# A change to a kernel

A Trainium2 kernel in Tile. Each change is traced through the code before it is run; then its result is given, and at the end why.

## The inputs

From the reference program:

~~~python
kernel_name = 'mk_gnn_resnorm_d4_gnn_r16_a76f2f'
~~~

The reference program's inputs, by name, type and shape:

~~~text
x: float32 [6250, 256]
src: int32 [100000]
dst: int32 [100000]
edge_attr_128: float32 [100000, 128]
edge_weight: float32 [100000]
L0_gnn_W: float32 [256, 256]
L0_gnn_b: float32 [256]
L1_gnn_W1: float32 [256, 256]
L1_gnn_b1: float32 [256]
L1_gnn_W2: float32 [256, 256]
L1_gnn_b2: float32 [256]
L1_gnn_eps: float32 []
L1_gnn_gamma: float32 [256]
L1_gnn_beta: float32 [256]
L2_gnn_eps: float32 [1]
L2_gnn_W1: float32 [256, 256]
L2_gnn_b1: float32 [256]
L2_gnn_g1: float32 [256]
L2_gnn_be1: float32 [256]
L2_gnn_W2: float32 [256, 256]
L2_gnn_b2: float32 [256]
L2_gnn_g2: float32 [256]
L2_gnn_be2: float32 [256]
L3_gnn_w_W: float32 [256, 256]
L3_gnn_w_b: float32 [256]
L3_gnn_ew_W: float32 [128, 256]
L3_gnn_ew_b: float32 [256]
L3_gnn_a_W: float32 [768, 1]
L3_gnn_a_b: float32 [1]
~~~

## The kernel

This version passes the check below. Parts that the changes do not touch are left out, as marked.

~~~python
import math
import concourse.bass as bass
import concourse.tile as tile
from concourse import mybir
from concourse.masks import make_identity
FT = mybir.dt.float32
I32 = mybir.dt.int32
AF = mybir.ActivationFunctionType
OP = mybir.AluOpType
AX = mybir.AxisListType
DVE = mybir.EngineType.DVE
PSUM = bass.MemoryType.PSUM
DRAM = bass.MemoryType.DRAM
P = 128
N = 6250
D = 256
DK = D // P
E = 100000
DE = 128
NB = -(-N // P)
EC = E // P
ET = E - P * EC
NCOL = EC + 1
REG = 16
T = -(-((E + 127 * NB) // P) // REG) * REG
TCH = -(-T // P)
GRP = 4
LN_EPS = 1e-5
SLOPE = 0.2
NEG = -1e30
IN_RANGE = "block numbers are clamped to 0..NB-1 on the chip"
F32R = mybir.dt.float32r
BF16 = mybir.dt.bfloat16
F16 = mybir.dt.float16
I16 = mybir.dt.int16
GT = -(-E // (P * P))
GF = E // (P * P)
STRETCHES = [(0, NCOL, 0, 17)]
# ... lines 39 to 45 stand in the diff
def _windows(rows):
    p = rows / N
    out = []
    for c0, c1, t0, n in STRETCHES:
        lo, hi = [], []
        for d in range(NB + 1):
            e = E * _below(d)
            past = min(max(e - c0 * P, 0.0), (c1 - c0) * P)
            sd = (past * p * (1 - p) + p * p * e * (1 - _below(d))) ** 0.5
            at = p * min(max(e - c0 * P, -1e9), 1e9)
            lo.append(0 if d == 0 else at - SURE * sd)
            hi.append(0 if d == 0 else at + SURE * sd)
        for t in range(n):
            ds = [d for d in range(NB) if lo[d] <= 128 * t + 127 and hi[d + 1] > 128 * t]
            out.append((ds[0], ds[-1] + 1) if ds else (NB - 1, NB))
    return out
def _d_tiles(b):
    p = _below(b + 1) - _below(b)
    return math.ceil((E * p + SURE * (E * p * (1 - p)) ** 0.5) / P)
WINDOWS = [_windows(min(P, N - b * P)) for b in range(NB)]
W_MAX = max(hi - lo for w in WINDOWS for lo, hi in w)
FIRST = 20
NA = NB - FIRST
D_TILES = [0] * H1 + [_d_tiles(b) for b in range(H1, NB)]
D_FIRST = [sum(D_TILES[:b]) for b in range(NB)]
D_ROOM = [E] * H1 + [P * t for t in D_TILES[H1:]]
TD = sum(D_TILES)
D_PAD = P * max(D_TILES)
W0 = 2 * D
W3 = D + 2
AWAY = -1e38
CHUNK = 6
PLACED = 192
NONE = N // 2
def _placed(c):
    p, q = (N - (NB - 1) * P) / N, P / N
    lo = p * c * P - 4 * (p * c * P) ** 0.5
    hi = q * (c + 1) * P + 4 * (q * (c + 1) * P) ** 0.5
    return max(0, math.floor(lo / P)), math.floor(hi / P) + 1
IN = [_placed(c) for c in range(PLACED)]
T_PLACED = max(hi for lo, hi in IN)
class Ctx:
    pass
def rows_of(b):
    return min(P, N - b * P)
def make_consts(k):
    nc, c = k.nc, k.const
    k.ident = c.tile([P, P], FT, name="ident")
    make_identity(nc, k.ident)
    k.iota_row = c.tile([P, P], FT, name="iota_row")
    nc.gpsimd.iota(k.iota_row, pattern=[[1, P]], base=0, channel_multiplier=0,
                   allow_small_or_imprecise_dtypes=True)
    k.iota_p = c.tile([P, 1], FT, name="iota_p")
    nc.gpsimd.iota(k.iota_p, pattern=[[0, 1]], base=0, channel_multiplier=1,
                   allow_small_or_imprecise_dtypes=True)
    k.eps = c.tile([P, 1], FT, name="eps")
    nc.vector.memset(k.eps, LN_EPS)
def bcast_row(k, pool, vec, n, name):
    t = pool.tile([P, n], FT, name=name)
    k.nc.sync.dma_start(t, bass.AP(tensor=vec.tensor, offset=vec.offset, ap=[[0, P], [1, n]]))
    return t
def column(k, pool, vec, n, name):
    t = pool.tile([P, n], FT, name=name)
    with k.nc.allow_non_contiguous_dma(reason="a bias vector"):
        k.nc.sync.dma_start(t, bass.AP(tensor=vec.tensor, offset=vec.offset, ap=[[1, P], [P, n]]))
    return t
def weight(k, pool, w, rows, cols, name):
    t = pool.tile([P, rows // P, cols], FT, name=name)
    k.nc.sync.dma_start(t, w.rearrange("(c p) m -> p c m", p=P))
    return t
def load_edges(k, pool, vec, dt, name, pad):
    t = pool.tile([P, NCOL], dt, name=name)
    k.nc.vector.memset(t, pad)
    k.nc.sync.dma_start(t[:, :EC], vec[0:P * EC].rearrange("(p c) -> p c", p=P))
    k.nc.sync.dma_start(t[:ET, EC:], vec[P * EC:E].rearrange("(p o) -> p o", o=1))
# ... lines 121 to 132 left out
    before = k.psum.tile([P, NB], FT, name="ps_a")
    nc.tensor.matmul(before, k.upper, cnt, start=True, stop=True)
# ... lines 135 to 188 left out
def edge_scores(k, pool, attr, ew_w, ew_b, a_w, out):
    nc = k.nc
    w = weight(k, pool, ew_w, DE, D, "ew_w")
# ... lines 192 to 194 left out
    def chunk(at, n_e, cols, dst):
# ... lines 196 to 219 left out
        nc.scalar.copy(dst, pt[:n_e, :cols])
# ... lines 221 to 223 left out
        at = pool.tile([P, step, DE], FT, name="at", bufs=3)
        nc.sync.dma_start(at[:, :n, :], full[:, c0:c0 + n, :])
        chunk(at, P, n, out[:, c0:c0 + n])
    at = pool.tile([P, step, DE], FT, name="at", bufs=3)
    nc.sync.dma_start(at[:ET, 0, :], attr[P * EC:E, :])
    chunk(at, ET, 1, out[:ET, EC:NCOL])
def blocks_of(k, bt_row, t0):
    _, v = k.nc.values_load_multi_w_load_instructions(
# ... lines 232 to 234 left out
def aggregate(k, table, width, idx, loc, scale, bt_row, prepare=None):
    nc = k.nc
    nc.vector.memset(k.acc, 0.0)
    with k.tc.tile_pool(name="gather", bufs=1) as pool:
        for t0 in range(0, T, REG):
            blk = blocks_of(k, bt_row, t0)
            if prepare is not None:
                prepare(t0, blk)
            for t in range(t0, t0 + REG):
# ... lines 244 to 248 left out
                if scale is None:
# ... lines 250 to 255 left out
                a = k.acc[:, bass.ds(blk[t - t0], 1), :width]
# ... lines 257 to 267 left out
def transposed(k, dst, src):
    pt = k.psum.tile([P, DK, P], FT, name="ps_a")
    for j in range(DK):
        k.nc.tensor.transpose(pt[:, j, :], src[:, j * P:(j + 1) * P], k.ident)
    k.nc.scalar.copy(dst, pt)
# ... lines 273 to 286 left out
def groups():
    for b0 in range(0, NB, GRP):
        yield b0, min(GRP, NB - b0)
def linear_table(k, pool, w, b, table):
    nc = k.nc
    w_raw = weight(k, pool, w, D, D, "w_raw")
    w_t = pool.tile([P, DK, D], FT, name="w_t")
    for o in range(DK):
        transposed(k, w_t[:, :, o * P:(o + 1) * P], w_raw[:, o, :])
# ... lines 296 to 304 left out
def finish_l0(k, pool, table):
    for b in range(NB):
        y = pool.tile([P, D], FT, name="y0", bufs=3)
        k.nc.vector.tensor_add(y, k.x[:, b, :], k.acc[:, b, :D])
        layernorm(k, pool, k.x[:, b, :], y)
        store_block(k, table, b, k.x[:, b, :])
def finish_l1(k, pool, a, table):
    nc = k.nc
    w1 = weight(k, pool, a["L1_gnn_W1"], D, D, "w1")
    w2 = weight(k, pool, a["L1_gnn_W2"], D, D, "w2")
# ... lines 315 to 319 left out
    for b0, n in groups():
        z_t = pool.tile([P, DK, GRP * P], FT, name="z_t", bufs=2)
        for i in range(n):
            z = pool.tile([P, D], FT, name="z1", bufs=3)
            nc.vector.scalar_tensor_tensor(z, k.x[:, b0 + i, :], eps1, k.acc[:, b0 + i, :D],
                                           op0=OP.mult, op1=OP.add)
            transposed(k, z_t[:, :, i * P:(i + 1) * P], z)
        y_t = pool.tile([P, DK, GRP * P], FT, name="y_t", bufs=2)
        for o in range(DK):
            py = k.psum.tile([P, GRP * P], FT, name="ps_b")
            times_t(k, py[:, :n * P], w1, z_t[:, :, :n * P], o)
# ... lines 331 to 357 left out
def finish_l2(k, pool, a):
    nc = k.nc
    w1 = weight(k, pool, a["L2_gnn_W1"], D, D, "w1")
    w2 = weight(k, pool, a["L2_gnn_W2"], D, D, "w2")
# ... lines 362 to 367 left out
    def linear(c, b0, n, w, rhs_t, bias, stats):
        valid = min(N, (b0 + n) * P) - b0 * P
        for o in range(DK):
            py = k.psum.tile([P, GRP * P], FT, name="ps_b")
# ... lines 372 to 375 left out
    def normed(b0, n, scale, shift):
        y_t = pool.tile([P, DK, GRP * P], FT, name="y_t", bufs=2)
# ... lines 378 to 381 left out
    for c, (b0, n) in enumerate(groups()):
        h_t = pool.tile([P, DK, GRP * P], FT, name="z_t", bufs=2)
        for i in range(n):
            h = pool.tile([P, D], FT, name="z1", bufs=3)
            nc.vector.scalar_tensor_tensor(h, k.x[:, b0 + i, :], eps1, k.acc[:, b0 + i, :D],
# ... lines 387 to 390 left out
    for c, (b0, n) in enumerate(groups()):
        linear(c, b0, n, w2, normed(b0, n, scale, shift), b2, st[1])
    scale, shift = batchnorm(k, pool, st[1], g2, be2, "2")
    for b0, n in groups():
# ... lines 395 to 403 left out
def rows_everywhere(k, dst, src):
    for b0, n in groups():
        pb = k.psum.tile([P, GRP * P], FT, name="ps_a")
# ... lines 407 to 409 left out
        k.nc.scalar.copy(dst[:, b0 * P:(b0 + n) * P], pb[:, :n * P])
def attention_nodes(k, pool, a, table, sj_table, si):
    nc = k.nc
    w = weight(k, pool, a["L3_gnn_w_W"], D, D, "w1")
# ... lines 414 to 423 left out
        z = pool.tile([P, D], FT, name="z1", bufs=3)
# ... lines 425 to 474 left out
def finish_l3(k, pool, out):
    nc = k.nc
    for b in range(NB):
        x = k.x[:, b, :]
        rs = pool.tile([P, 1], FT, name="rs", bufs=3)
        nc.vector.tensor_scalar(rs, k.acc[:, b, D:], 1e-30, None, op0=OP.max)
        nc.vector.reciprocal(rs, rs)
        o = pool.tile([P, D], FT, name="o3", bufs=3)
        nc.vector.tensor_scalar(o, k.acc[:, b, :D], rs, None, op0=OP.mult)
# ... lines 484 to 495 left out
    at = shift + GF * P * P
# ... lines 497 to 499 left out
def to_columns(k, psum, dst, src):
    for g0 in range(0, GT, 4):
# ... lines 502 to 506 left out
        k.nc.scalar.copy(dst[:, g0 * P:g0 * P + w], pt[:, :w])
class Slots:
# ... lines 509 to 518 left out
        self.before = pool.tile([P, P], F16, name="before")
        nc.vector.tensor_scalar(self.before, k.iota_row, k.iota_p, None, op0=OP.is_gt)
# ... lines 521 to 541 left out
    def counts(self, oh):
        nc, rows = self.k.nc, self.ROWS
        self.cnt = [self.psum.tile([P, 512], FT, name="ps_rk", bufs=3) for _ in range(2)]
# ... lines 545 to 570 left out
        nc.tensor.matmul(rk, self.before, oh, start=True, stop=False)
# ... lines 572 to 587 left out
class Scores:
    STEP = 12
    def __init__(self, k, pool, psum, attr, ew_w, ew_b, a_w, out, ready):
# ... lines 591 to 596 left out
        with k.tc.tile_pool(name="score_in", bufs=1) as tmp:
# ... lines 598 to 624 left out
        self.at, self.a_t = {}, {}
# ... lines 626 to 628 left out
        at = self.at[c] = self.pool.tile([P, self.STEP, DE], FT, name="at", bufs=2)
# ... lines 630 to 635 left out
    def turn(self, pool, i):
        c0, n, n_e = self.units[i]
        at, off = (self.at[EC], 0) if c0 == EC else (self.at[c0 // self.STEP * self.STEP], c0 % self.STEP)
# ... lines 639 to 643 left out
        self.k.nc.scalar.copy(a_t[:, :w_all], pa[:, :w_all])
# ... lines 645 to 676 left out
class Placed:
    def __init__(self, k, pool, psum, slots, rec, out):
# ... lines 679 to 681 left out
        self.at = pool.tile([P, PLACED], FT, name="place")
# ... lines 683 to 693 left out
        self.acc, self.rhs = {}, {}
    def halves(self, f, c0, c1):
        x, hi, lo = self.rec[:, c0:c1, f], self.v[:, c0:c1, f], self.v[:, c0:c1, f + 2]
        self.k.nc.scalar.copy(hi, x)
# ... lines 698 to 707 left out
        slot = []
# ... lines 709 to 714 left out
    def use(self, c0):
        nc = self.k.nc
        rhs, slot = self.rhs.pop(c0)
        for j in range(4):
            lo, hi = IN[c0 + j]
            for t in range(lo, hi):
                cols = [c for c, (l, h) in enumerate(IN) if l <= t < h]
                if c0 + j == cols[0]:
                    self.acc[t] = self.psum.tile([P, NB, 6], FT, name="ps_rk", bufs=3)
                nc.tensor.matmul(self.acc[t].rearrange("p b f -> p (b f)"), slot[j][:, (t - lo) * P:(t - lo + 1) * P],
                                 rhs[:, j, :, :].rearrange("p b f -> p (b f)"), start=(c0 + j == cols[0]),
                                 stop=(c0 + j == cols[-1]))
                if c0 + j == cols[-1]:
                    acc = self.acc.pop(t)
                    nc.scalar.copy(self.out[:, :, t, :], acc[:, :, 0:4])
                    nc.vector.tensor_add(self.out[:, :, t, 2:], self.out[:, :, t, 2:], acc[:, :, 4:6])
# ... lines 731 to 745 left out
def halves(k, hi, lo, x):
    k.nc.scalar.copy(hi.bitcast(F32R), x)
    k.nc.vector.tensor_sub(lo.bitcast(F32R), x, hi)
def load_block(k, pool, table, b, name="xb", bufs=3):
    t = pool.tile([P, D], FT, name=name, bufs=bufs)
    n = rows_of(b)
    if n < P:
        k.nc.vector.memset(t, 0.0)
    k.nc.sync.dma_start(t[:n, :], table[b * P:b * P + n, :])
    return t
# ... lines 756 to 777 left out
def most_pairs(d0, d1):
# ... lines 779 to 785 left out
    every = [count(d) for d in range(0, H1, 4)]
    return max(n for n, _ in every), max(n for _, n in every)
class Pairs:
    def __init__(self, k, pool, b, d0, d1, loc, rel):
        self.b, self.d0, self.d1 = b, d0, d1
        self.tiles = [t for t in range(S_TILES) if WINDOWS[b][t][0] < d1 and WINDOWS[b][t][1] > d0]
# ... lines 792 to 800 left out
        self.at, o = {}, 0
# ... lines 802 to 827 left out
        self.at, o = [], 0
# ... lines 829 to 833 left out
        assert all(self.of(d) for d in blocks)
# ... lines 835 to 837 left out
def by_source(k, pool, psum, hot, h, table, width, idx, loc, rel, load, finish, scale=None):
    nc = k.nc
    near = [Near(b, h) for b in range(NB)]
    units = [(b, q) for b in range(NB) for q in range(len(near[b].quads))]
    nn, nf = max(v.n for v in near), S_TILES - min(v.n for v in near)
    pairs = max(v.pairs for v in near)
    exact = scale is not None
    sides, far, sums, later = {}, {}, {}, []
    def open_block(b):
        v, s = near[b], b * S_TILES
# ... lines 848 to 873 left out
    def build(i):
        b, q = units[i]
        v = near[b]
        if q == 0:
            load(b)
            if b + 1 < NB:
                open_block(b + 1)
        od, by_s = sides[b]
        pa = psum.tile([P, 4 * P], FT, name="ps_q", bufs=2 if exact else 5)
        n = len(v.quads[q])
        for j, d in enumerate(v.quads[q]):
            steps = [(t, x) for t in v.of(d) for x in by_s]
            for m, (t, x) in enumerate(steps):
                o = (v.at[t] + d) * P
                nc.tensor.matmul(pa[:, j * P:(j + 1) * P], od[:, o:o + P], x[:, t, :], start=(m == 0),
                                 stop=(m == len(steps) - 1))
        a = pool.tile([P, 4, P], FT if exact else F32R, name="a_hi", bufs=4)
        nc.scalar.copy(a[:, :n, :].rearrange("p j s -> p (j s)"), pa[:, :n * P])
        return a
    def product(ps, a, row, start, stop):
        if exact:
            nc.tensor.matmul(ps, a, row, start=start, stop=stop)
        else:
            sum_halves(k, ps, a, row, start, stop)
    def use(i, a):
        b, q = units[i]
        v = near[b]
        if q == 0:
            sums[b] = psum.tile([P, D], FT, name="ps_g", bufs=2)
        ps, m, n_q = sums[b], S_TILES - v.n, len(v.quads)
        if later:
            later.pop(0)()
        for j in range(q * m // n_q, (q + 1) * m // n_q):
            g = pool.tile([P, width], FT, name="g", bufs=16 if exact else 8)
            col = b * S_TILES + v.n + j
            gather(k, g, table, idx[:, col:col + 1])
            product(ps, far[b][j], g, j == 0, False)
        ds = v.quads[q]
        for j, d in enumerate(ds):
            product(ps, a[:, j, :], hot(d), False, q == n_q - 1 and j == len(ds) - 1)
        if q == n_q - 1:
            later.extend(finish(b, ps))
            del sides[b], far[b], sums[b]
    with k.tc.manual_schedule():
        open_block(0)
        stages(len(units), 2, build, use)
        for f in later:
            f()
def direct_l0(k, pool, psum, a, hot, table, idx, loc, rel, keep, out_rows, out_x):
    nc = k.nc
    made = {}
    more = pool.tile([P, H0 - FIRST, W0], FT, name="more_rows")
    nc.sync.dma_start(more, table[FIRST * P:H0 * P, :].rearrange("(b p) d -> p b d", p=P))
    def load(b):
        made[b, "x"] = load_block(k, pool, a["x"], b)
    def finish(b, ps):
        y = made[b, "y"] = pool.tile([P, D], FT, name="y0", bufs=3)
        def add():
            nc.vector.tensor_add(y, made.pop((b, "x")), ps)
            made[b, "ln"] = spread(k, pool, y)
        def norm():
            normalized(k, y, y, *made.pop((b, "ln")))
            t = keep[:, b, :] if b < NA else pool.tile([P, W0], FT, name="hl", bufs=2)
            halves(k, t[:, :D], t[:, D:], y)
            store_block(k, out_rows, b, t, W0)
            store_block(k, out_x, b, y)
        return [add, norm]
    by_source(k, pool, psum, lambda d: hot[:, d, :] if d < FIRST else more[:, d - FIRST, :], H0, table, W0, idx, loc, rel, load, finish)
def direct_l1(k, pool, psum, a, rows_at, table, idx_d, loc_d, loc, rel, x_in, out_x):
    nc = k.nc
    w1 = weight(k, pool, a["L1_gnn_W1"], D, D, "w1")
    w2 = weight(k, pool, a["L1_gnn_W2"], D, D, "w2")
    b1 = column(k, pool, a["L1_gnn_b1"], DK, "b1")
    b2 = bcast_row(k, pool, a["L1_gnn_b2"], D, "b2")
    gamma = bcast_row(k, pool, a["L1_gnn_gamma"], D, "gamma")
    beta = bcast_row(k, pool, a["L1_gnn_beta"], D, "beta")
    eps1 = one_plus(k, pool, a["L1_gnn_eps"], "eps1")
    scaled = pool.tile([P, P], FT, name="scaled")
    nc.vector.tensor_scalar(scaled, k.ident, eps1, None, op0=OP.mult)
    later = []
# ... lines 954 to 964 stand in the diff
            for o in range(DK):
                py = psum.tile([P, GRP * P], FT, name="ps_b", bufs=2)
                times_t(k, py[:, :n * P], w1, self.z_t[:, :, :n * P], o)
                nc.scalar.activation(self.y_t[:, o, :n * P], py[:, :n * P], AF.Relu, bias=b1[:, o:o + 1])
        def second(self, i):
            self.pr[i] = psum.tile([P, GRP * P], FT, name="ps_b", bufs=2)[:, :D]
            times(k, self.pr[i], self.y_t[:, :, i * P:(i + 1) * P], w2)
        def sums(self, i):
            r = self.r[i] = pool.tile([P, D], FT, name="r1", bufs=3)
            nc.vector.tensor_add(r, b2, self.pr.pop(i))
            nc.vector.tensor_add(r, r, self.x[i])
            self.ln[i] = spread(k, pool, r)
        def middle(self, i):
            r, (mv, rs) = self.r[i], self.ln[i]
            nc.vector.reciprocal(rs, rs)
            nc.vector.scalar_tensor_tensor(r, r, mv[:, 0:1], gamma, op0=OP.subtract, op1=OP.mult)
            nc.vector.scalar_tensor_tensor(r, r, rs, beta, op0=OP.mult, op1=OP.add)
            nc.vector.scalar_tensor_tensor(r, r, 0.0, self.x.pop(i), op0=OP.max, op1=OP.add)
            self.ln[i] = spread(k, pool, r)
        def end(self, i):
            mv, rs = self.ln.pop(i)
            nc.vector.reciprocal(rs, rs)
            less = pool.tile([P, 1], FT, name="less1", bufs=3)
            nc.vector.tensor_scalar(less, mv[:, 0:1], rs, -1.0, op0=OP.mult, op1=OP.mult)
            y = pool.tile([P, D], FT, name="y1", bufs=2)
            nc.scalar.activation(y, self.r.pop(i), AF.Identity, bias=less, scale=rs)
            store_block(k, out_x, self.b0 + i, y)
        def pieces(self):
            def piece(m):
                for f, lag in ((self.second, 0), (self.end, 3), (self.middle, 2), (self.sums, 1)):
                    if 0 <= m - lag < self.n:
                        f(m - lag)
            return [self.first] + [lambda m=m: piece(m) for m in range(self.n + 3)]
    def after(*fs):
        later.extend(fs)
    chunks = [(b, c0, min(CHUNK, D_TILES[b] - c0)) for b in range(H1, NB) for c0 in range(0, D_TILES[b], CHUNK)]
    opened, far_group, far_sum = {}, {}, {}
    def open_chunk(c):
        b, c0, m = chunks[c]
        at = D_FIRST[b] + c0
        if c0 == 0:
            i = (b - H1) % GRP
            if i == 0:
                far_group[b] = Group(b, min(GRP, NB - b))
            far_group[b - i].load(i)
        s = pool.tile([P, CHUNK, P], F32R, name="cs", bufs=2)
        one_hots(k, s[:, :m, :], loc_d[:, at:at + m])
        rows = []
        for j in range(m):
            rows.append(pool.tile([P, W0], FT, name="g", bufs=11))
            gather(k, rows[-1], table, idx_d[:, at + j:at + j + 1])
        opened[c] = s, rows
    def use_chunk(c):
        b, c0, m = chunks[c]
        s, rows = opened.pop(c)
        if c0 == 0:
            far_sum[b] = psum.tile([P, D], FT, name="ps_g", bufs=1)
        ps = far_sum[b]
        for j in range(m):
            sum_halves(k, ps, s[:, j, :], rows[j], start=(c0 + j == 0), stop=(c0 + j == D_TILES[b] - 1))
        if c0 + m == D_TILES[b]:
            i = (b - H1) % GRP
            g = far_group[b - i]
            z = pool.tile([P, D], FT, name="z1", bufs=2)
            nc.vector.scalar_tensor_tensor(z, g.x[i], eps1, far_sum.pop(b), op0=OP.mult, op1=OP.add)
            after(lambda: g.turn(i, z))
            if i == g.n - 1:
                after(*g.pieces())
        if c + 1 < len(chunks):
            open_chunk(c + 1)
    steps = [(d0, b) for d0 in range(0, H1, 4) for b in range(NB)]
    ones, sums, near_group, made = {}, {}, {}, {}
    def open_step(i):
        d0, b = steps[i]
        ones[i] = Pairs(k, pool, b, d0, d0 + 4, loc, rel)
    def build(i):
        d0, b = steps[i]
        p = ones.pop(i)
        pa = psum.tile([P, 4 * P], FT, name="ps_q", bufs=2)
        for m, t in enumerate(p.tiles):
            lo, hi = p.spans[t]
            new = next((d for d in range(lo, hi) if p.of(d)[0] == t), hi)
            for d, e in ((lo, new), (new, hi)):
                if d < e:
                    nc.tensor.matmul(pa[:, (d - d0) * P:(e - d0) * P], p.by_source(t), p.by_target(t, d, e - d),
                                     start=(m == 0), stop=(m == len(p.tiles) - 1 and e == hi))
        at = made[i] = pool.tile([P, 4 * P], F32R, name="a_hi", bufs=3)
        nc.scalar.copy(at, pa)
    def use(i):
        d0, b = steps[i]
        at, n = made.pop(i), rows_of(b)
        if b == 0:
            sums[0] = psum.tile([P, DK, 4 * P], FT, name="ps_acc", bufs=1)
        acc = sums[0]
        for o in range(DK):
            for part in range(2):
                row = rows_at(b)[:n, part * D + o * P:part * D + (o + 1) * P]
# ... lines 1062 to 1079 stand in the diff
        open_chunk(0)
        done = 0
        for i in range(len(steps) + 1):
            if i + 1 < len(steps):
# ... lines 1084 to 1090 stand in the diff
                use(i - 1)
            want = min(len(chunks), (i + 1) * len(chunks) // (len(steps) - 10))
            while done < want:
                use_chunk(done)
                done += 1
        while later:
            later.pop(0)()
def direct_l2(k, pool, a, hot, idx, loc, rel, scale, x_in, out_rows, out_x, si):
    nc = k.nc
    w1 = weight(k, pool, a["L2_gnn_W1"], D, D, "w1")
    w2 = weight(k, pool, a["L2_gnn_W2"], D, D, "w2")
    b1, g1, be1, b2, g2, be2 = (column(k, pool, a[f"L2_gnn_{n}"], DK, f"c_{n}")
                                for n in ("b1", "g1", "be1", "b2", "g2", "be2"))
    eps1 = one_plus(k, pool, a["L2_gnn_eps"], "eps1")
    big = pool.tile([P, DK, NB * P], FT, name="big")
    n_chunks = len(list(groups()))
    st = [pool.tile([P, DK, n_chunks, nc.vector.BN_STATS_DIM], FT, name=f"st{i}") for i in (1, 2)]
    def linear(c, b0, n, w, rhs_t, bias, stats):
        valid = min(N, (b0 + n) * P) - b0 * P
        for o in range(DK):
            py = k.psum.tile([P, GRP * P], FT, name="ps_b")
            times_t(k, py[:, :n * P], w, rhs_t[:, :, :n * P], o)
            z = big[:, o, b0 * P:(b0 + n) * P]
            nc.scalar.activation(z, py[:, :n * P], AF.Identity, bias=bias[:, o:o + 1])
            nc.vector.bn_stats(stats[:, o, c, :], z[:, :valid])
    def normed(pool, b0, n, scale, shift):
        y_t = pool.tile([P, DK, GRP * P], FT, name="y_t", bufs=2)
        for o in range(DK):
            nc.scalar.activation(y_t[:, o, :n * P], big[:, o, b0 * P:(b0 + n) * P], AF.Relu,
                                 bias=shift[:, o:o + 1], scale=scale[:, o:o + 1])
        return y_t
    with (
        k.tc.tile_pool(name="d2s", bufs=1) as s2,
        k.tc.tile_pool(name="d2s_ps", bufs=2, space=PSUM) as psum,
    ):
        k.psum = psum
        h_t, x_of = {}, {}
        def load(b):
            x_of[b] = load_block(k, s2, x_in, b)
        def finish(b, ps):
            c, i = divmod(b, GRP)
            n = min(GRP, NB - c * GRP)
            z = s2.tile([P, D], FT, name="z1", bufs=2)
            def add():
                nc.vector.scalar_tensor_tensor(z, x_of.pop(b), eps1, ps, op0=OP.mult, op1=OP.add)
            def turn():
                if i == 0:
                    h_t[c] = s2.tile([P, DK, GRP * P], FT, name="z_t", bufs=2)
                transposed(k, h_t[c][:, :, i * P:(i + 1) * P], z)
            def first():
                linear(c, c * GRP, n, w1, h_t.pop(c), b1, st[0])
            return [add, turn] + [first] * (i == n - 1)
        by_source(k, s2, psum, lambda d: hot[:, d, :], H2, x_in, D, idx, loc, rel, load, finish, scale)
    with (
        k.tc.tile_pool(name="d2t", bufs=1) as pool2,
        k.tc.tile_pool(name="d2t_ps", bufs=2, space=PSUM) as psum,
    ):
        k.psum = psum
        rows = AttentionRows(k, pool2, psum, a, out_rows, out_x, si)
        group = list(groups())
        y_t, made = {}, {}
        with k.tc.manual_schedule():
            s, shift = batchnorm(k, pool, st[0], g1, be1, "1")
            y_t[0] = normed(pool2, *group[0], s, shift)
            for c, (b0, n) in enumerate(group):
                if c + 1 < len(group):
                    y_t[c + 1] = normed(pool2, *group[c + 1], s, shift)
                linear(c, b0, n, w2, y_t.pop(c), b2, st[1])
            s, shift = batchnorm(k, pool, st[1], g2, be2, "2")
            def load(b):
                made[b, "x"] = load_block(k, pool2, x_in, b, bufs=4)
            def norm(b):
                c, i = divmod(b, GRP)
                if i == 0:
                    y_t[c] = normed(pool2, *group[c], s, shift)
            def add(b):
                c, i = divmod(b, GRP)
# ... lines 1168 to 1188 left out
class AttentionRows:
    def __init__(self, k, pool, psum, a, table, out_x, si):
        self.k, self.pool, self.psum, self.table, self.si = k, pool, psum, table, si
        self.w = weight(k, pool, a["L3_gnn_w_W"], D, D, "w3")
# ... lines 1193 to 1197 left out
    def turn(self, b, x):
# ... lines 1199 to 1202 left out
        self.k.nc.scalar.copy(self.x_t[b], pt)
# ... lines 1204 to 1221 left out
def node_rows(k, pool, psum, loc, rows):
    nc = k.nc
    for t0 in range(0, TS, P):
# ... lines 1225 to 1228 left out
        nc.scalar.copy(r[:n, :], pt[:n, :])
        nc.sync.dma_start(rows[t0:t0 + n, :], r[:n, :])
def direct_l3(k, pool, psum, table, out, idx, loc, rel, te, si, node_row, x_in, also):
    nc = k.nc
    n = S_TILES
    near = [near_tiles(b, H3) for b in range(NB)]
    nn, nf = max(near), n - min(near)
    pairs = max(sum(hi - lo for lo, hi in WINDOWS[b][:near[b]]) for b in range(NB))
    made = {}
    hot = pool.tile([P, H3, W3], FT, name="hot3")
    for d in range(H3):
# ... lines 1240 to 1242 left out
    sj = pool.tile([P, H3 * P], FT, name="sj_row")
    for d0 in range(0, H3, 4):
        w = min(4, H3 - d0)
# ... lines 1246 to 1248 left out
        nc.scalar.copy(sj[:, d0 * P:(d0 + w) * P], pe[:, :w * P])
    def rows(b):
        g = made[b, "g"] = pool.tile([P, nf, W3], FT, name="g3", bufs=4)
        for j in range(near[b], n):
            gather(k, g[:, j - near[b], :], table, idx[:, b * n + j:b * n + j + 1])
# ... lines 1254 to 1266 left out
    def near_scores(b):
# ... lines 1268 to 1270 left out
        for t in range(near[b]):
# ... lines 1272 to 1279 left out
    def scores(b):
        ep, m = made[b, "ep"], near[b]
# ... lines 1282 to 1291 left out
    def largest(b):
        off = made.pop((b, "off"))
        m = None
        for t0 in range(0, n, 4):
# ... lines 1296 to 1298 left out
            nc.vector.tensor_tensor_reduce(far[:, :w * P], made[b, "pe"].pop(t0)[:, :w * P],
                                           off[:, t0 * P:(t0 + w) * P], 1.0, AWAY if last is None else last, OP.add,
# ... lines 1301 to 1317 left out
    def weights(b):
        m = near[b]
# ... lines 1320 to 1337 left out
    def matrices(b):
        od, osw = made.pop((b, "od")), made.pop((b, "osw"))
        w, o, at = WINDOWS[b], 0, []
        for t in range(near[b]):
            at.append(o - w[t][0])
            o += w[t][1] - w[t][0]
        mats = made[b, "mats"] = pool.tile([P, H3, P], FT, name="mats", bufs=2)
        made[b, "blocks"] = [d for d in range(H3) if any(w[t][0] <= d < w[t][1] for t in range(near[b]))]
        for d0 in range(0, len(made[b, "blocks"]), 4):
            ds = made[b, "blocks"][d0:d0 + 4]
            pa = psum.tile([P, 4 * P], FT, name="ps_q", bufs=2)
            for j, d in enumerate(ds):
                steps = [(t, i) for t in range(near[b]) if w[t][0] <= d < w[t][1] for i in range(3)]
# ... lines 1351 to 1355 left out
            nc.scalar.copy(mats[:, ds[0]:ds[0] + len(ds), :].rearrange("p j s -> p (j s)"), pa[:, :len(ds) * P])
    def sums(b):
        g, s, mats = made.pop((b, "g")), made.pop((b, "s")), made.pop((b, "mats"))
        ps = made[b, "sum"] = psum.tile([P, D + 1], FT, name="ps_g", bufs=2)
        for j in range(n - near[b]):
# ... lines 1361 to 1364 left out
    def nodes(b):
        made[b, "x"] = load_block(k, pool, x_in, b)
# ... lines 1367 to 1398 left out
def read_lists(k, rec, placed, base, idx, loc, rel):
    nc = k.nc
    with k.tc.tile_pool(name="lists_in", bufs=1) as pool:
        for b0, b1 in ((0, 4), (4, NB - 1), (NB - 1, NB)):
# ... lines 1403 to 1419 left out
    for i, (b0, b1) in enumerate(((0, NB - 1), (NB - 1, NB))):
# ... lines 1421 to 1437 left out
def direct(k, a, out, dram, lists, bad):
# ... lines 1439 to 1460 left out
    with tc.tile_pool(name="rows", bufs=1) as rows:
        first = rows.tile([P, FIRST, W0], FT, name="first_rows")
        with tc.tile_pool(name="placed", bufs=1) as pool:
# ... lines 1464 to 1466 left out
        with (
            tc.tile_pool(name="node_rows", bufs=1) as pool,
            tc.tile_pool(name="node_rows_ps", bufs=2, space=PSUM) as psum,
        ):
            node_rows(k, pool, psum, loc_s, node_row)
        with tc.tile_pool(name="kept", bufs=1) as kept:
            keep = kept.tile([P, NA, W0], FT, name="keep")
            with (
                tc.tile_pool(name="d0", bufs=1) as pool,
                tc.tile_pool(name="d0_ps", bufs=2, space=PSUM) as psum,
# ... lines 1477 to 1481 left out
            with (
                tc.tile_pool(name="d1", bufs=1) as pool,
                tc.tile_pool(name="d1_ps", bufs=1, space=PSUM) as psum,
# ... lines 1485 to 1488 left out
    with tc.tile_pool(name="d2", bufs=1) as pool:
        hot = pool.tile([P, H2, D], FT, name="hot2")
        nc.sync.dma_start(hot, xs[2][0:H2 * P, :].rearrange("(b p) d -> p b d", p=P))
        w = pool.tile([P, TS], FT, name="w")
        w8 = [pool.tile([P, TS], BF16, name=f"w8_{i}") for i in range(3)]
        with tc.tile_pool(name="weights_in", bufs=1) as tmp:
            r = read_records(k, tmp, rec)
            nc.vector.tensor_copy(te, r[:, :, 3])
            nc.scalar.copy(w, r[:, :, 2])
            rest = tmp.tile([P, TS], FT, name="rest")
            nc.scalar.copy(w8[0], r[:, :, 2])
            nc.vector.tensor_sub(rest, r[:, :, 2], w8[0])
            nc.scalar.copy(w8[1], rest)
            nc.vector.tensor_sub(w8[2], rest, w8[1])
        direct_l2(k, pool, a, hot, idx_s, loc_s, rel, (w, w8), xs[2], rows3, xs[3], si)
    with (
        tc.tile_pool(name="d3", bufs=1) as pool,
        tc.tile_pool(name="d3_ps", bufs=2, space=PSUM) as psum,
# ... lines 1507 to 1509 left out
def general(k, a, out, dram):
    nc, tc = k.nc, k.tc
    with tc.tile_pool(name="edges", bufs=1) as edges:
# ... lines 1513 to 1526 left out
        with tc.tile_pool(name="sort", bufs=1) as sort:
# ... lines 1528 to 1544 left out
            place(k, sort, key_d, addr_d, bt_d)
            r_d = sort.tile([P, NCOL, 2], FT, name="r_d")
            nc.vector.tensor_copy(r_d[:, :, 0], key_s)
            nc.vector.tensor_single_scalar(lo, key_d, P - 1, op=OP.bitwise_and)
            nc.vector.tensor_copy(r_d[:, :, 1], lo)
            scatter(k, r_d, addr_d, rec_d, "scatter_d")
            with tc.tile_pool(name="lin", bufs=1) as lin:
                linear_table(k, lin, a["L0_gnn_W"], a["L0_gnn_b"], tab[0])
            addr_s = sort.tile([P, NCOL], I32, name="addr_s")
            place(k, sort, key_s, addr_s, bt_s)
            r_s = sort.tile([P, NCOL, 4], FT, name="r_s")
            nc.vector.tensor_copy(r_s[:, :, 0], key_d)
            nc.vector.tensor_single_scalar(lo, key_s, P - 1, op=OP.bitwise_and)
            nc.vector.tensor_copy(r_s[:, :, 1], lo)
            nc.vector.tensor_copy(r_s[:, :, 2], wt)
            with tc.tile_pool(name="score", bufs=1) as score:
                edge_scores(k, score, a["edge_attr_128"], a["L3_gnn_ew_W"], a["L3_gnn_ew_b"],
                            a["L3_gnn_a_W"], r_s[:, :, 3])
            scatter(k, r_s, addr_s, rec_s, "scatter_s")
        with tc.tile_pool(name="sorted", bufs=1) as pool:
            for rec, n, cols in ((rec_s, 4, (idx_s, loc_s, w_s, t_s)), (rec_d, 2, (idx_d, loc_d))):
                r = pool.tile([P, T, n], FT, name=f"sorted{n}")
                nc.sync.dma_start(r.rearrange("p t f -> p (t f)"),
                                  rec.rearrange("(p t) f -> p (t f)", p=P))
                for i, c in enumerate(cols):
                    nc.vector.tensor_copy(c, r[:, :, i])
        with tc.tile_pool(name="acc", bufs=1) as acc:
            k.acc = acc.tile([P, NB, D + 1], FT, name="acc")
            aggregate(k, tab[0], D, idx_s, loc_s, None, bt_s)
            with tc.tile_pool(name="l0", bufs=1) as pool:
                finish_l0(k, pool, tab[1])
            aggregate(k, tab[1], D, idx_d, loc_d, None, bt_d)
            with tc.tile_pool(name="l1", bufs=1) as pool:
                finish_l1(k, pool, a, tab[2])
            aggregate(k, tab[2], D, idx_s, loc_s, w_s, bt_s)
            with tc.tile_pool(name="l2", bufs=1) as pool:
                finish_l2(k, pool, a)
            with tc.tile_pool(name="l3", bufs=1) as l3:
                si = l3.tile([P, NB], FT, name="si")
                segmax = l3.tile([P, NB], FT, name="segmax")
                e = l3.tile([P, T], FT, name="e")
                rows = l3.tile([P, NB * P], FT, name="rows")
                with tc.tile_pool(name="l3n", bufs=1) as pool:
                    attention_nodes(k, pool, a, tab[3], sj_table, si)
                rows_everywhere(k, rows, si)
                with tc.tile_pool(name="l3s", bufs=1) as pool:
                    attention_scores(k, pool, sj_table, idx_s, loc_s, t_s, rows, bt_s, e, segmax)
                max_rows = l3.tile([P, NB * P], FT, name="max_rows")
                rows_everywhere(k, max_rows, segmax)
                me = l3.tile([P, T], FT, name="me")
                def weights(t0, blk):
                    s = slice(t0, t0 + REG)
                    for t in range(t0, t0 + REG):
                        lookup(k, l3, me, t, loc_s, max_rows, blk[t - t0])
                    nc.vector.tensor_sub(e[:, s], e[:, s], me[:, s])
                    nc.scalar.activation(e[:, s], e[:, s], AF.Exp)
                aggregate(k, tab[3], D + 1, idx_s, loc_s, e, bt_s, prepare=weights)
                finish_l3(k, l3, out)
def prepare(k, a, table0, first, rec, placed, ends, idx_d, loc_d, bad):
    nc, tc = k.nc, k.tc
    far = (NB + 1) * P
    flat = lambda t: t.rearrange("p g c -> p (g c)")
    with (
        tc.tile_pool(name="prep", bufs=1) as prep,
        tc.tile_pool(name="prep_ps", bufs=2, space=PSUM) as ps,
    ):
        k.psum = ps
        addr = prep.tile([P, NCOL], I32, name="addr")
        r_s = prep.tile([P, NCOL, 4], FT, name="r_s")
        over = prep.tile([NB, 1], FT, name="over")
        sb = prep.tile([P, NCOL], F16, name="sb")
        slots = Slots(k, prep, ps, sb, addr, over)
        src = load_columns(k, prep, a["src"], I32, "src_c", far)
        dst = load_columns(k, prep, a["dst"], I32, "dst_c", far)
# ... lines 1619 to 1625 stand in the diff
                nc.gpsimd.memset(none[:, :, i], v)
            f1, f2 = (cols.tile([P, GT, P], FT, name=f"f{i}") for i in range(2))
            with tc.tile_pool(name="blocks", bufs=1) as blocks:
                tmp = blocks.tile([P, GT, P], I32, name="tmp")
                nc.vector.tensor_single_scalar(flat(tmp), flat(src), 7, op=OP.arith_shift_right)
                nc.vector.tensor_copy(flat(f1), flat(tmp))
            to_columns(k, ps, sb, f1)
            wt = load_columns(k, cols, a["edge_weight"], FT, "wt_c", 0.0)
            to = rec.rearrange("(p t) f -> p (t f)", p=P)[:, :TS * 4].rearrange("p (r f) -> p r f", r=49)
            nc.sync.dma_start(to, none.rearrange("p t f -> p (t f)").unsqueeze(1).to_broadcast([P, 49, TS // 49 * 4]))
            nc.vector.tensor_single_scalar(flat(src), flat(src), P - 1, op=OP.bitwise_and)
            nc.vector.tensor_copy(flat(f2), flat(src))
            nc.vector.tensor_copy(flat(f1), flat(dst))
            for c in scores.order[:2]:
                scores.load(c)
            with tc.tile_pool(name="ranks", bufs=1) as ranks:
                oh = ranks.tile([P, NB, NCOL], F16, name="oh")
                slots.counts(oh)
                to_columns(k, ps, r_s[:, :, 1], f2)
                to_columns(k, ps, r_s[:, :, 0], f1)
                to_columns(k, ps, r_s[:, :, 2], wt)
                slots.bases()
                lo, hi = slots.PARTS[0]
                for b in range(NB):
                    slots.rank(0, b, oh[:, b, lo:hi])
                slots.rows(0)
        with tc.tile_pool(name="score", bufs=1) as pool:
            nxt = load_columns(k, pool, a["dst"], I32, "nxt_c", far, shift=1)
            extra = {}
            def at(i, f, *v):
                extra.setdefault(i, []).append(lambda: f(*v))
            def rank(b):
                lo, hi = slots.PARTS[1]
                t = pool.tile([P, NCOL], F16, name="oh1", bufs=3)[:, :hi - lo]
                slots.hot(t, b, lo, hi)
                slots.rank(1, b, t)
            for b in range(NB):
                at(b // 3 + 2, rank, b)
# ... lines 1664 to 1669 stand in the diff
            def turn_weight(o):
                transposed(k, w_t[:, :, o * P:(o + 1) * P], w_raw[:, o, :])
            def turn(b):
                x_ts[b] = pool.tile([P, DK, P], FT, name="x_t", bufs=2)
                transposed(k, x_ts[b], load_block(k, pool, a["x"], b))
            def row(b):
                ph = ps.tile([P, D + 1], FT, name="ps_b", bufs=3)[:, :D]
                times(k, ph, x_ts.pop(b), w_t)
                h = pool.tile([P, D], FT, name="h", bufs=2)
                nc.vector.tensor_add(h, bias, ph)
                t = first[:, b, :] if b < FIRST else pool.tile([P, W0], FT, name="hl", bufs=2)
                halves(k, t[:, :D], t[:, D:], h)
                store_block(k, table0, b, t, W0)
            for o in range(DK):
                at(30 + o, turn_weight, o)
            for b in range(NB):
                at(33 + 3 * b, turn, b)
                at(35 + 3 * b, row, b)
            for vec, col, v in ((a["src"], ends[0], 0), (a["dst"], ends[1], 2 * far)):
                nc.sync.dma_start(col[:E], vec)
                t = pool.tile([P, D_PAD // P], I32, name=f"behind{v}")
                nc.gpsimd.memset(t, v)
                nc.sync.dma_start(col[E:].rearrange("(p t) -> p t", p=P), t)
            cnt = pool.tile([P, NB + 1], FT, name="cnt")
            db = pool.tile([P, GT * P], FT, name="db")
            late = pool.tile([P, GT * P], FT, name="late")
            ones = pool.tile([P, P], FT, name="ones_pp")
            def blocks():
                nc.vector.memset(ones, 1.0)
                for i, f in ((dst, db), (nxt, late)):
                    nc.vector.tensor_single_scalar(flat(i), flat(i), 7, op=OP.arith_shift_right)
                    nc.vector.tensor_copy(f, flat(i))
                nc.vector.tensor_tensor(late, late, db, op=OP.is_lt)
                nc.vector.tensor_reduce(cnt[:, NB:], late, AX.X, OP.add)
            def count(b):
                t = pool.tile([P, GT * P], FT, name="oh2", bufs=1)
                nc.vector.tensor_scalar(t, db, float(b), None, op0=OP.is_equal, op1=OP.add,
                                        accum_out=cnt[:, b:b + 1])
            def limits():
                total = ps.tile([1, NB + 1], FT, name="ps_a")
                nc.tensor.matmul(total, ones[:, :1], cnt, start=True, stop=True)
                n_d = pool.tile([1, NB + 1], FT, name="n_d")
                nc.vector.tensor_copy(n_d, total)
                end = pool.tile([1, NB], FT, name="end")
                nc.vector.tensor_tensor_scan(end, ones[:1, :NB], n_d[:, :NB], 0.0, op0=OP.mult, op1=OP.add)
                starts = pool.tile([1, NB], I32, name="starts")
                nc.vector.tensor_sub(starts, end, n_d[:, :NB])
                room = pool.tile([1, NB], FT, name="room")
                for b in range(NB):
                    nc.vector.memset(room[:, b:b + 1], float(D_ROOM[b]))
                wrong = pool.tile([1, NB + 2], FT, name="wrong")
                nc.vector.tensor_tensor(wrong[:, :NB], n_d[:, :NB], room, op=OP.is_gt)
                nc.vector.tensor_copy(wrong[:, NB:NB + 1], n_d[:, NB:])
                n_over = ps.tile([1, 1], FT, name="ps_a")
                nc.tensor.matmul(n_over, ones[:NB, :1], over, start=True, stop=True)
                nc.vector.tensor_copy(wrong[:, NB + 1:], n_over)
                nc.vector.tensor_reduce(bad, wrong, AX.X, OP.add)
                return starts
            to = pool.tile([P, TD], I32, name="dst_d")
            begin = {}
            def addresses(starts, b0):
                n = min(REG, NB - b0)
                _, v = nc.values_load_multi_w_load_instructions(
                    starts[0:1, b0:b0 + n], engines=[mybir.EngineType.SP], min_val=0, max_val=E,
                    skip_runtime_bounds_check_because="counts of edges")
                begin.update(zip(range(b0, b0 + n), v))
            def edges(b, col, into):
                t = slice(D_FIRST[b], D_FIRST[b] + D_TILES[b])
                nc.sync.dma_start(into[:, t], col[bass.ds(begin[b], P * D_TILES[b])].rearrange("(p t) -> p t", p=P))
            def local():
                for b in range(H1, NB):
                    t = slice(D_FIRST[b], D_FIRST[b] + D_TILES[b])
                    nc.vector.tensor_scalar(loc_d[:, t], to[:, t], -float(b * P), None, op0=OP.add)
            got = []
            i0 = 44 + NB // 2
            at(i0, lambda: got.append(limits()))
            for b in range(H1, NB):
                if (b - H1) % REG == 0:
                    at(i0 + 2 + 3 * (b - H1), lambda b=b: addresses(got[0], b))
                at(i0 + 3 + 3 * (b - H1), edges, b, ends[0], idx_d)
                at(i0 + 4 + 3 * (b - H1), edges, b, ends[1], to)
            at(i0 + 6 + 3 * (NB - H1), local)
# ... lines 1752 to 1756 left out
def gnn(tc, a, out):
# ... lines 1758 to 1760 left out
    with (
        tc.tile_pool(name="const", bufs=1) as const,
        tc.tile_pool(name="dram", bufs=1, space=DRAM) as dram,
    ):
# ... lines 1765 to 1767 left out
        with tc.tile_pool(name="lists", bufs=1) as lists:
# ... lines 1769 to 1771 left out
        _, (v,) = nc.values_load_multi_w_load_instructions(
            flag, min_val=0, max_val=1, skip_runtime_bounds_check_because="0 or 1")
        with tc.If(v == 1):
            with tc.tile_pool(name="psum_g", bufs=2, space=PSUM) as psum:
                k.psum = psum
                general(k, a, out, dram)
_INS = [
    "x", "src", "dst", "edge_attr_128", "edge_weight", "L0_gnn_W", "L0_gnn_b", "L1_gnn_W1", "L1_gnn_b1",
# ... lines 1780 to 1783 left out
def kernel(**inputs):
# ... lines 1785 to 1789 left out
    for name in _INS:
        v = np.asarray(inputs[name])
# ... lines 1792 to 1800 left out
~~~

## The check

Each version is built for the chip and then run in the instruction-level simulator with its race detector on. The run must end, and the outputs must be finite and agree with the reference within bounds. A version can fail by a data race, a semaphore race, a deadlock, NaN or inf, wrong values, a read of memory that it has not written, or a refusal by the build. The simulator fills memory that was never written with NaN and refuses most reads of bytes that still belong to an earlier tile. Tile gives a tile its slot at its first write; tiles of one tag take their slots in the order in which the code first writes them, while other ready work may be reordered; a deadlock over slots is found when the kernel is built.

## Change 1, to the kernel above

~~~diff
--- before.py
+++ after.py
@@ -39,7 +39,7 @@
 S_TILES = sum(n for _, _, _, n in STRETCHES)
 TS = NB * S_TILES
 S_ROWS = -(-(S_TILES * P * NB + E) // P)
-H0, H1, H2, H3 = 24, 16, 9, 3
+H0, H1, H2, H3 = 24, 12, 9, 3
 SURE = 3.5
 def _below(d):
     return min(1.0, d * P / N) ** 0.5
@@ -954,11 +954,16 @@
     class Group:
         def __init__(self, b0, n):
             self.b0, self.n, self.x, self.r, self.ln, self.pr = b0, n, {}, {}, {}, {}
-            self.z_t = pool.tile([P, DK, GRP * P], FT, name="z_t", bufs=2)
+            self.z_t = None
+        def inputs(self):
+            if self.z_t is None:
+                self.z_t = pool.tile([P, DK, GRP * P], FT, name="z_t", bufs=2)
+            return self.z_t
         def load(self, i):
-            self.x[i] = load_block(k, pool, x_in, self.b0 + i, name="x1", bufs=12)
+            near = self.b0 < H1
+            self.x[i] = load_block(k, pool, x_in, self.b0 + i, name="xn" if near else "x1", bufs=4 if near else 8)
         def turn(self, i, z):
-            transposed(k, self.z_t[:, :, i * P:(i + 1) * P], z)
+            transposed(k, self.inputs()[:, :, i * P:(i + 1) * P], z)
         def first(self):
             n = self.n
             self.y_t = pool.tile([P, DK, GRP * P], FT, name="y_t", bufs=2)
@@ -1062,18 +1067,18 @@
                 nc.tensor.matmul(acc[:, o, :], row.bitcast(F32R), at[:n, :], start=(b == 0 and part == 0),
                                  stop=(b == NB - 1 and part == 1))
         g = near_group.get(d0)
-        if b == 8:
+        if b == 18:
             g = near_group[d0] = Group(d0, 4)
             for j in range(4):
                 g.load(j)
-        if 16 <= b < 20:
-            j = b - 16
+        if 26 <= b < 30:
+            j = b - 26
             for o in range(DK):
                 nc.tensor.matmul(acc[:, o, j * P:(j + 1) * P], g.x[j][:, o * P:(o + 1) * P], scaled, start=False,
                                  stop=False)
         if b == NB - 1:
             for o in range(DK):
-                nc.scalar.copy(g.z_t[:, o, :], acc[:, o, :])
+                nc.scalar.copy(g.inputs()[:, o, :], acc[:, o, :])
             after(*g.pieces())
     with k.tc.manual_schedule():
         open_step(0)
@@ -1084,7 +1089,7 @@
                 open_step(i + 1)
             if i < len(steps):
                 build(i)
-            for _ in range(2 if len(later) > 9 else 1):
+            for _ in range(1 + len(later) // 7):
                 if later:
                     later.pop(0)()
             if i:
@@ -1619,7 +1624,6 @@
         scatter = Scatter(k, r_s, addr, rec, "scatter")
         scores = Scores(k, prep, ps, a["edge_attr_128"], a["L3_gnn_ew_W"], a["L3_gnn_ew_b"], a["L3_gnn_a_W"],
                         r_s[:, :, 3], scatter.columns)
-        w_raw = weight(k, prep, a["L0_gnn_W"], D, D, "w_raw")
         with tc.tile_pool(name="cols", bufs=1) as cols:
             none = cols.tile([P, TS // 49, 4], FT, name="none")
             for i, v in enumerate((float(NONE), -1.0, 0.0, 0.0)):
@@ -1664,6 +1668,7 @@
             at(NB // 3 + 3, slots.rows, 1)
             at(NB // 3 + 4, slots.too_many)
             at(NB // 3 + 4, lambda: setattr(scores, "placed", Placed(k, pool, ps, slots, r_s, placed)))
+            w_raw = weight(k, pool, a["L0_gnn_W"], D, D, "w_raw")
             w_t = pool.tile([P, DK, D], FT, name="w_t")
             bias = bcast_row(k, pool, a["L0_gnn_b"], D, "b_row")
             x_ts = {}
~~~

### Trace

**Step 1. The diff.**
- H1 16 → 12. This touches D_TILES, D_FIRST, D_ROOM, TD, D_PAD, the L1 far blocks (now 12..48) and `steps` (now 3·49 = 147).
- Group: `z_t` (bufs=2) is made on first use through `inputs()`. x tiles split from `x1` (12) into `xn` (4, near) and `x1` (8, far).
- `use`: near loads move from b=8 to b=18, the scaled matmuls from 16..19 to 26..29, and the PSUM copy goes through `inputs()`.
- Pop rate of `later`: `2 if len > 9 else 1` becomes `1 + len(later) // 7`.
- prepare: `w_raw` [128,2,256] moves from pool `prep` to pool `score`.

**Step 2. Far lists.** For b=12, p = 0.51598−0.49574 = 0.02024, so 2024+156 = 2180 edges give 18 tiles. Block 25 gives 1548 → 13 tiles, block 26 gives 1520 → 12, block 48 gives 8. TD grows by under 72 columns, about 0.3 KB per list. The x tiles stay at 12 KB. The full SBUF sum cannot be formed from the printed lines, and growth is small.

**Step 3. Prepare schedule.** `addresses` runs for b=12, 28, 44. Does any block lose its registers early? Block 27's second `edges` sits at i0+4+45 = i0+49 and `addresses(28)` at i0+2+48 = i0+50, so block 27 is read first. The last item, `local`, is at 68+6+111 = 185. The loop over units is left out; PLACED = 192 columns does not settle its length.

**Step 4. w_raw.** It is written by `weight(k, pool, ...)` before `turn_weight` (at 30, 31) reads it, and the name is bound in the enclosing function before any closure runs. No other printed reader in prepare exists.

**Step 5. Near x tiles.** Group d0=0 loads at step 18, is read by matmuls at 26..29, and its pieces are appended in iteration 49. The next load is in iteration 68. Four `xn` slots need `middle(3)` popped by then. Step 7 shows the 8 pieces gone by iteration 56, so this closes. `near_group.get(d0)` is set at b=18, before 26.

**Step 6. z_t.** `later` is FIFO: a far group's `first` precedes the next group's first `turn`. One far z_t plus one near z_t are live, which fits two slots. The lazy tile changes nothing here, since a slot is given at first write.

**Step 7. The queue against `z1` bufs=2.** `use_chunk` writes z directly: `z = pool.tile([P, D], FT, name="z1", bufs=2)`, then `nc.vector.scalar_tensor_tensor(z, ...)`. Its reader is only queued: `after(lambda: g.turn(i, z))`. Is `turn` of block b−2 always popped before block b's z is written?

Chunks: blocks 12..25 have 3 each (42), blocks 26..48 have 2 each (46), total 88. `want = (i+1)*88//137`. Count n is reached at i = ceil(1.5568·n)−1. The end of a group of four adds 1 turn + 8 pieces; near adds 8 at iterations 49, 98 and 147. Within an iteration the pops come first, then `use`, then chunks.

First trips: block 12 finishes at i=4, 13 at 9, 14 at 14, 15 at 18. The queue is 9 at the end of 18, then 7, 5, 4, 3; block 16 at 23 leaves 3, empty at 26. Block 18 comes at 32. Safe.

Burst at 49: the queue goes 0 → 8, then 6 at 50. Block 22 at 51 puts its turn at position 6, and it is popped at 57. Block 24 finishes at 60. Safe.

Steady late trips: group end at 84 gives 9, then 7, 5. Turn 32 enters at 87 at position 5 and is popped at 92; block 34 finishes at 93. Safe by one iteration.

**Step 8. Burst at 98.** Block 35 (n=62) ends its group at i=96: the queue was empty, so length 9.
- 97: 9 → two pops → 7.
- 98: 7 → two pops → 5, then near adds 8: 13.
- 99: two pops → 11; block 36 (n=64) writes z and its turn is 12th.
- 100: 12 → 10. 101: 10 → 8. 102: 8 → 6; block 37 adds its turn: 7, with turn 36 at position 6.
- 103: 7 → two pops → 5, turn 36 at position 4.
- 104: one pop, position 3. 105: 4 entries, one pop, position 2.
- 105, afterwards: 106·88//137 = 68, so block 38 finishes and writes a third z.

z36 and z37 both hold slots and both turns are still queued. Turn 36 comes out at 107. The write of z38 needs z36 released, and z36's only reader is written later.

**Step 9. Could the engines get round this?** The code is under `manual_schedule`. Suppose PE may run ahead of the blocked VectorE write. Turn 36's transposes come at iteration 107 after `build(107)`. That build needs the `Pairs` one-hots from `open_step(107)`, written in iteration 106, after z38. If they are built on VectorE, they queue behind z38 in strict FIFO, as the Trainium skill's PSUM page states for that engine. Then z38 waits for turn 36, turn 36 for build(107), and build(107) for VectorE behind z38. The engine of the one-hots is in left-out lines. In plain code order the wait is already unsatisfiable.

**Step 10. Did the old constants avoid it?** With H1=16: 76 chunks over 186 iterations, about 4.9 iterations per two-chunk block. At the burst at 147 turn 40 is already 4th in the queue. Turn 41 enters at 151 at position 7 and leaves at 158, before block 43 at 161. The old version kept the invariant; the faster far rate with a pop rate of only 2 for lengths 7..13 breaks it.

**Step 11. x1 with 8 slots.** Block 36 is loaded at 96 into block 28's slot. Block 28's group ended at 84 and its queue had drained by 94, so this closes.

**Step 12. Weighing.** Values, operands and the w_raw move hold. The slot cycle on `z1` at iteration 105 follows from printed counts and does not depend on timing. It is expected to be found as a deadlock while the kernel is being built. The remaining doubt is how the manual schedule orders the engines.

Verdict before the run: it deadlocks (chance of passing: 14 in 100).

### Result

The version deadlocked.

~~~text
DeadlockException: Deadlock detected!
Tile g_27420 (needed by I-27423, InstDMACopy from kernel.py::773) is waiting for a slot of tag 'g' (without tag= or offset=, a tile's tag is its name) of pool 'd1' (bufs=11); all of that tag's slots are held by g_27275, g_27279, g_27283, g_27287, g_27291, g_27295, g_27363, g_27367, g_27371, g_27375, g_27416.
Tile z1_27269 (needed by I-27270, InstTensorScalarPtr from kernel.py::1034) is waiting for a slot of tag 'z1' (without tag= or offset=, a tile's tag is its name) of pool 'd1' (bufs=2); all of that tag's slots are held by z1_26849, z1_27052.
If the tiles on a line above must be live at the same time, raise bufs= for their tag or give some of them another tag.
  line 1802, in kernel: with tile.TileContext(nc) as tc:
~~~

## Trying a fix

Step 8 found it: `z1_27269`, at line 1034, finds both slots held by `z1_26849` and `z1_27052`, whose turns remain queued; `g_27420` probably waits behind it. A repair must issue the older turn before a third `z`, whatever the queue's length; no extra space is needed.

~~~diff
--- before.py
+++ after.py
@@ -1004,5 +1004,5 @@
         later.extend(fs)
     chunks = [(b, c0, min(CHUNK, D_TILES[b] - c0)) for b in range(H1, NB) for c0 in range(0, D_TILES[b], CHUNK)]
-    opened, far_group, far_sum = {}, {}, {}
+    opened, far_group, far_sum, turns = {}, {}, {}, []
     def open_chunk(c):
         b, c0, m = chunks[c]
@@ -1031,7 +1031,10 @@
             i = (b - H1) % GRP
             g = far_group[b - i]
+            while len(turns) > 1:
+                later.pop(0)()
             z = pool.tile([P, D], FT, name="z1", bufs=2)
             nc.vector.scalar_tensor_tensor(z, g.x[i], eps1, far_sum.pop(b), op0=OP.mult, op1=OP.add)
-            after(lambda: g.turn(i, z))
+            turns.append(b)
+            after(lambda: (turns.pop(0), g.turn(i, z)))
             if i == g.n - 1:
                 after(*g.pieces())
~~~

At most one turn is queued when `z` is made, so one of two slots has its reader issued. The queue stays FIFO, so a group's pieces also leave before the eight `x1` slots come round. No tile or bank is added. Pieces now may run between a chunk's sums and its `z`, but they use other PSUM tags. The left-out loop in `prepare` and space in later pools could hide a second fault. Chance of passing: 77 in 100.

The patched version passed the check.

The run confirms that this deadlock is gone and that no fault behind it fails the check; it does not show which block the waiting `z1` belonged to, and the patched version was not run on a chip. The patch cures the fault and keeps every hunk of the change. It gives up some deferral, since pieces queued ahead of the older turn are issued with it. The pop rate was another place to mend. The words "A repair must issue the older turn before a third `z`" say too much: by the counts of step 8, a third `z1` slot would also have let block 38 write its `z`, at the price of one more tile, and block 39 finishes at iteration 108, after turn 36 is popped at 107.

## Why change 1 failed

The rule, from `bufs=2` and the queued reader in `use_chunk`: block b−2's turn must be issued before block b's `z` is written. No line of the kernel enforced this. Before the change the slower far rate protected it: about 4.9 iterations per two-chunk block let the pops keep ahead. The faster far rate took that margin away, although `1 + len(later) // 7` pops at no length fewer than the old rule did.

On a chip. The build stops while the instructions are being ordered, so no program exists and nothing reaches a chip.

The trace in hindsight. The verdict was right, and step 8 decided it: its queue lengths 9, 7, 13, 12, 7, 5, 4 and the pop of turn 36 at 107 recount exactly. Step 9 rested on left-out lines for the engine that builds the one-hots, so which link keeps TensorE from reaching turn 36 stays likely rather than shown. Step 10 counted one burst of the old schedule, at 147, and that count holds. The patched version settles the doubts on space, `w_raw`, the lazy `z_t` and the split x tags for the check, since it keeps them all.

To carry over. When a change alters how fast a queue of deferred readers fills or drains, replay its length per iteration through each burst and check that every slot's queued reader is popped before the write that reuses the slot.
